# A change to a kernel

A Trainium2 kernel in Tile for eight cores. Each change is traced through the code before it is run; then its result is given, and at the end why.

## The inputs

From the reference program:

~~~python
kernel_name = 'mk_prb_d1_jaxref_r8_4fb7e9'
~~~

The reference program's inputs, by name, type and shape, before any split over the cores:

~~~text
L0_attn_x: bfloat16 [1, 2048, 128]
L0_attn_w_qkv: bfloat16 [3072, 128]
L0_attn_w_fproj: bfloat16 [64, 32]
L0_attn_b_fproj: bfloat16 [64]
L0_attn_w_out: bfloat16 [128, 1024]
L0_attn_b_out: bfloat16 [128]
L0_ffn_w_router: bfloat16 [8, 128]
L0_ffn_w_gate: bfloat16 [256, 128]
L0_ffn_w_down: bfloat16 [8, 128, 256]
~~~

## The kernel

This version passes the check below. Parts that the changes do not touch are left out, as marked.

~~~python
import numpy as np
import ml_dtypes
from concourse import mybir
import concourse.bass as bass
from concourse.libnrt import PhysicalAddress
from concourse.replica_groups import get_dma_mask_from_physical, logical_to_physical_core_id
F = mybir.ActivationFunctionType
A = mybir.AluOpType
AX = mybir.AxisListType
BF = mybir.dt.bfloat16
F32 = mybir.dt.float32
N = 2048
D = 128
NT = 16
HD = 64
NE = 8
# ... lines 17 to 21 left out
def _tables():
# ... lines 23 to 28 left out
    cs = np.stack([np.tile(cos, (2, 1)), np.tile(sin, (2, 1))], axis=1)
# ... lines 30 to 32 left out
    ident = np.eye(128)
    tri = np.triu(np.ones((128, 128)), 1)
    return cs.astype(bf), four.astype(bf), np.concatenate([ident, tri], axis=1).astype(bf)
def _peers(arm):
    first = arm.logical - arm.logical % 8
    phys = [logical_to_physical_core_id(first + r, arm.node_id_4) for r in range(8)]
    return arm.logical % 8, arm.pa.phys, phys
def kernel(tc, ins, outs):
# ... lines 41 to 57 left out
    with (
        tc.sbuf_pool(name="const", bufs=1) as cp,
        tc.sbuf_pool(name="work", bufs=2) as wk,
        tc.psum_pool(name="ps", bufs=2) as ps,
# ... lines 62 to 72 stand in the diff
        cm = cp.tile([128, 256], BF, name="cm")
        ident = cm[:, 0:128]
        tri = cm[:, 128:256]
        wqk = cp.tile([128, 3, D], BF, name="wqk")
        cs = cp.tile([128, 2, N], BF, name="cs")
# ... lines 78 to 83 left out
        wds = cp.tile([128, NE, 256], BF, name="wds")
# ... lines 85 to 117 left out
        vaug = cp.tile([128, NT, 2, 65], BF, name="vaug")
# ... lines 119 to 123 left out
        xn = cp.tile([128, 9, D], BF, name="xn")
        xnT = cp.tile([128, N], BF, name="xnT")
        fenc = cp.tile([128, N], BF, name="fenc")
        qT = cp.tile([128, N], BF, name="qT")
        kT = cp.tile([128, N], BF, name="kT")
        recvA = cp.tile([128, 8, 256], BF, name="recvA")
        recvB = cp.tile([128, 8, 544], BF, name="recvB")
# ... lines 131 to 133 left out
        base = cp.tile([128, 2, D], F32, name="base")
        woT = cp.tile([128, 8, D], BF, name="woT")
# ... lines 136 to 139 left out
        wdT = cp.tile([128, 2, NE, D], BF, name="wdT")
# ... lines 141 to 144 left out
        warm = cp.tile([128, 512], BF, name="warm")
# ... lines 146 to 155 left out
        def head_weights(tw):
            nc.scalar.copy(wT[:, 0:3, :], tw[:, 0:384].rearrange("p (j d) -> p j d", j=3))
            src = tw[:, 0:256].rearrange("p (g i two) -> p g i two", g=4, two=2)
            dst = wT[:, 3:5, :].rearrange("p j (h two i) -> p (j h) two i", h=2, two=2)
            nc.scalar.mul(dst[:, :, 0, :], src[:, :, :, 1], -1.0)
            nc.scalar.copy(dst[:, :, 1, :], src[:, :, :, 0])
        def rs(i0, i1):
            sl = slice(i0, i1)
# ... lines 164 to 166 left out
        def norm(i, eng):
            eng.tensor_scalar(
                xn[:, i, :], xt[:, i, :], mv[:, i, 0:1], rstd[:, i : i + 1], op0=A.subtract, op1=A.mult
            )
        def xtr_mm(dst, c):
            for j in range(4):
                nc.tensor.transpose(dst[:, 128 * j : 128 * j + 128], xn[:, 4 * c + j, :], ident)
        def fe_mm(dst, c):
            nc.tensor.matmul(dst, wft[:], four[:, 512 * c : 512 * c + 512], start=True, stop=True)
# ... lines 176 to 188 stand in the diff
            for j in range(4):
                i = 4 * c + j
                nc.tensor.matmul(
                    dst[:, 128 * j : 128 * j + 128], xnT[:, 128 * i : 128 * i + 128], wT[:, 2, :], start=True, stop=True
                )
        v_done = set()
# ... lines 195 to 206 stand in the diff
                acc = ep.tile([128, NT, D], F32, name="acc")
                w3 = ep.tile([128, 3, D], BF, name="w3")
                qt = ep.tile([128, 128], BF, name="qt")
                wor = ep.tile([128, 128], BF, name="wor")
                fo = ep.tile([128, NT, D], BF, name="fo")
                pe = ep.tile([128, 2, 1024], BF, name="pe")
                pT = ep.tile([128, NT, 128], BF, name="pT")
                on = ep.tile([128, 2, 64], BF, name="on")
                oT = ep.tile([128, 128], BF, name="oTx")
                sm = ep.tile([128, 8], F32, name="sm")
                ht = ep.tile([128, 2, 128], BF, name="ht")
                eg = ep.tile([128, 2, 128], F32, name="eg")
                ye = ep.tile([128, NE, D], F32, name="yx")
                nc.sync.dma_start(out=xa[:], in_=xv)
                with tc.For_i(0, NT, 1) as i:
                    row = bass.ds(i, 1)
                    nc.vector.tensor_copy(qt[:], xnT[:, bass.ds(i * 128, 128)])
                    ph = S[0][:, 0, 0:256].rearrange("p (a t) -> p a t", a=2)
# ... lines 225 to 248 left out
                with tc.For_i(0, 8, 1) as r:
                    nc.sync.dma_start(
                        out=w3[:],
                        in_=wqkv[:, :].rearrange("(j o) d -> o j d", j=3)[bass.ds(r * 128, 128), :, :],
                    )
                    tw = S[2][:].bitcast(BF)[:, 0, :]
                    for j in range(3):
# ... lines 256 to 266 stand in the diff
                        for h in range(2):
                            hs = slice(64 * h, 64 * h + 64)
                            for c in range(4):
                                nc.tensor.matmul(
                                    S[c // 2][:, c % 2, :], qt[hs, :], kT[hs, 512 * c : 512 * c + 512],
# ... lines 272 to 279 left out
                            for k in range(2):
                                nc.scalar.activation(
                                    pe[:, k, :], S[k][:].rearrange("p a b -> p (a b)"), F.Exp,
                                    bias=sm[:, 3:4], scale=0.125, accum_out=sm[:, 4 + k : 5 + k],
                                )
                            tp = S[2][:].bitcast(BF).rearrange("p a b -> p (a b)")
                            for t in range(NT):
                                nc.tensor.transpose(
                                    tp[:, 128 * t : 128 * t + 128], pe[:, t // 8, 128 * (t % 8) : 128 * (t % 8) + 128], ident
                                )
# ... lines 290 to 309 stand in the diff
            ) as cc,
            tc.manual_schedule(engines={PE, ACT, DVE, POOL}),
        ):
            sem_a, sem_r, sem_b, sem_x = cc.sems[0], cc.sems[1], cc.sems[2:5], cc.sems[5]
            def warmup(dst, n):
                for _ in range(n):
                    nc.tensor.matmul(dst, warm[:, 0:128], warm[:], start=True, stop=True)
            def bn(i):
                nc.vector.bn_stats(st[:, i, :], xt[:, i, :])
            def ag(i):
# ... lines 320 to 326 stand in the diff
                ag(i)
# ... lines 328 to 341 stand in the diff
            xtr_mm(tx, 0)
            bn(7)
            bn(8)
            nc.vector.tensor_copy(xnT[:, 0:512], tx[:, 0:512])
            for i in range(4, 9):
                ag(i)
# ... lines 348 to 432 stand in the diff
                    in0=ov[:, :, :, 0:64],
                    in1=rec.unsqueeze(3).to_broadcast([128, 2, n, 64]),
                    op=A.mult,
                )
                return on
            def guard(i0, n):
                rec = recall[:, i0 : i0 + n, :]
                ge = wk.tile([128, n, 2], F32, name=f"ge{n}")
                nc.vector.tensor_scalar(ge[:], rec, 1.0 / SAFE, None, op0=A.is_ge)
                nc.vector.scalar_tensor_tensor(
                    out=flags[:, i0 : i0 + n, :], in0=rec, scalar=SAFE, in1=ge[:], op0=A.is_le, op1=A.mult
# ... lines 444 to 504 stand in the diff
                            pp[:, 128 * u : 128 * u + 128],
                            recvA[:, r, 128 * u : 128 * u + 128],
                            woT[:, r, :],
# ... lines 508 to 513 left out
                for arm in tc.SwitchCoreId([POOL]):
                    me, here, phys = _peers(arm)
                    if me == 0:
                        nc.gpsimd.tensor_copy(resall[:, 0, :, :], res[:])
                        inc = sum(get_dma_mask_from_physical(phys[r], here).bit_count() for r in range(1, 8))
                        cc.wait_inc(sem_r, inc, acquire=[resall[:]])
                    else:
                        pa = PhysicalAddress.from_phys(phys[0], node_id=arm.node_id_4)
                        cc.remote_dma(
                            resall[:, me, :, :],
                            res[:],
                            remote_sem=sem_r,
                            pid=pa.pnc,
                            routing_id=pa.rid,
                            dma_engine_mask=get_dma_mask_from_physical(here, phys[0]),
                        )
                nc.sync.dma_start(out=ov_out[:, 0:12, :], in_=resall[:, 0:6, :, :].rearrange("p r j d -> p (r j) d"))
# ... lines 531 to 537 stand in the diff
                            pp[:, 128 * u : 128 * u + 128],
                            recvB[:, r, c0 + 128 * u : c0 + 128 * u + 128],
                            woT[:, r, :],
# ... lines 541 to 543 left out
                fo = wk.tile([128, n, D], BF, name=f"fo{n}")
                nc.vector.tensor_tensor(
                    out=fo[:],
                    in0=pp[:, 0 : 128 * n].rearrange("p (u d) -> p u d", u=n),
                    in1=resall[:].rearrange("p r j d -> p (r j) d")[:, i0 : i0 + n, :],
                    op=A.add,
                )
# ... lines 551 to 557 stand in the diff
                nc.vector.tensor_copy(wrT[:], tr[:, 0:8])
                nc.vector.tensor_copy(wgT[:], tr[:, 128:384])
            lg = cp.tile([128, NT, NE], F32, name="lg")
            mx = [cp.tile([128, NT], F32, name=f"m{k}") for k in range(2)]
            sel = cp.tile([128, NT, NE], BF, name="sel")
            eqs = [cp.tile([128, NT, NE], BF, name=f"eq{k}") for k in range(2)]
            rank = cp.tile([128, NE], BF, name="rank")
            for e in range(NE):
                nc.gpsimd.memset(rank[:, e : e + 1], float(NE - e))
            lg2 = cp.tile([128, NT, NE], F32, name="lg2")
            fmx = [cp.tile([128, NT], BF, name=f"fm{k}") for k in range(2)]
            def first_max(k, cur):
                eq, bc = eqs[k], [128, NT, NE]
                tt(eq[:], cur[:], mx[k][:].unsqueeze(2).to_broadcast(bc), A.is_ge)
                tt(eq[:], eq[:], rank[:].unsqueeze(1).to_broadcast(bc), A.mult)
# ... lines 573 to 579 stand in the diff
                    )
                nc.vector.tensor_copy(lg[:], pl[:, 0:128].rearrange("p (i e) -> p i e", e=NE))
            def r_first():
                nc.vector.tensor_reduce(mx[0][:], lg[:], axis=AX.X, op=A.max)
                tt(lgE[:], lg[:], mx[0][:].unsqueeze(2).to_broadcast([128, NT, NE]), A.subtract)
                first_max(0, lg)
            def r_second():
# ... lines 587 to 592 left out
            def r_sum():
                nc.gpsimd.tensor_tensor(out=sel[:], in0=eqs[0][:], in1=eqs[1][:], op=A.add)
                inc = cp.tile([128, NT, NE], BF, name="inc")
                nc.gpsimd.memset(inc[:, 0, :], 0.0)
                for i in range(1, NT):
                    nc.gpsimd.tensor_tensor(out=inc[:, i, :], in0=inc[:, i - 1, :], in1=sel[:, i - 1, :], op=A.add)
                tot = cp.tile([128, NE], BF, name="tot")
                nc.gpsimd.tensor_tensor(out=tot[:], in0=inc[:, NT - 1, :], in1=sel[:, NT - 1, :], op=A.add)
# ... lines 601 to 607 stand in the diff
                posn = cp.tile([128, NT, NE], F32, name="posn")
                nc.vector.tensor_tensor(
                    out=posn[:], in0=inc[:], in1=room[:].unsqueeze(1).to_broadcast([128, NT, NE]), op=A.add
                )
                nc.vector.scalar_tensor_tensor(
                    out=posn[:], in0=posn[:], scalar=float(CAP), in1=sel[:], op0=A.is_lt, op1=A.mult
# ... lines 614 to 623 left out
                nc.vector.tensor_tensor(
                    out=comb[:], in0=comb[:], in1=ksum[:].unsqueeze(2).to_broadcast([128, NT, NE]), op=A.mult
                )
            def f_wd(g):
# ... lines 628 to 636 stand in the diff
            sg = cp.tile([128, 512], F32, name="sg")
            hs = cp.tile([128, 512], F32, name="hs")
# ... lines 639 to 645 stand in the diff
                    )
# ... lines 647 to 654 stand in the diff
                    nc.vector.tensor_scalar(sg[:], sg[:], 1.0, None, op0=A.add)
                nc.vector.reciprocal(sg[:, sl], sg[:, sl])
                nc.gpsimd.tensor_tensor(
                    out=hT[:].rearrange("p a t -> p (a t)")[:, sl], in0=hs[:, sl], in1=sg[:, sl], op=A.mult
                )
            def f_own():
                nc.vector.tensor_copy(xo[:], xnT[:, bass.ds(vpid * 256, 256)])
# ... lines 662 to 828 stand in the diff
            nc.vector.tensor_reduce(low[:], pg[0:1, 0, 0:256], axis=AX.X, op=A.min)
            nc.vector.tensor_scalar(bad[:], low[:], 127.5, None, op0=A.is_lt)
        unsafe = nc.values_load(bad[0:1, 0:1], min_val=0, max_val=1)
        with tc.If(unsafe > 0):
            exact()
~~~

## The check

Each version is built for the chip and then run in the instruction-level simulator with its race detector on. The run must end, and the outputs must be finite and agree with the reference within bounds. A version can fail by a data race, a semaphore race, a deadlock, NaN or inf, wrong values, a read of memory that it has not written, or a refusal by the build. The simulator fills memory that was never written with NaN and refuses most reads of bytes that still belong to an earlier tile. Tile gives a tile its slot at its first write; tiles of one tag take their slots in the order in which the code first writes them, while other ready work may be reordered; a deadlock over slots is found when the kernel is built.

## Change 1, to the kernel above

~~~diff
--- before.py
+++ after.py
@@ -62,11 +62,11 @@
     ):
         nc.scalar.preload_act_table_set("natural_log_exp_and_others")
         S = [ps.tile([128, 2, 512], F32, tag=f"s{k}", bufs=1, name=f"s{k}") for k in range(3)]
-        O = ps.tile([128, 2, 512], F32, tag="o", bufs=1, name="o")
-        pick = [0]
+        O = ps.tile([128, 512], F32, tag="o", bufs=1, name="o")
+        X = ps.tile([128, 512], F32, tag="x", bufs=1, name="x")
+        bank = [X[:]]
         def slot(dt=F32):
-            t = S[pick[0]]
-            return t if dt == F32 else t[:].bitcast(dt)
+            return bank[0] if dt == F32 else bank[0].bitcast(dt)
         xt = cp.tile([128, 9, D], BF, name="xt")
         xb = cp.tile([128, 2, D], BF, name="xb")
         xv = x[0, :, :].rearrange("(p i) d -> p i d", i=NT)
@@ -176,13 +176,15 @@
         def proj(ps_ap, j, sl):
             nc.tensor.matmul(ps_ap, wT[:, j, :], xnT[:, sl], start=True, stop=True)
         def rope_u(c, j, dst):
-            sl = slice(512 * c, 512 * c + 512)
+            sl = slice(256 * c, 256 * c + 256)
             pa = slot()
-            proj(pa[:, 0, :], j, sl)
-            proj(pa[:, 1, :], 3 + j, sl)
-            t1 = wk.tile([128, 2, 512], BF, name="t1")
-            nc.vector.tensor_tensor(out=t1[:], in0=pa[:], in1=cs[:, :, sl], op=A.mult)
-            t3 = wk.tile([128, 512], BF, name="t3")
+            proj(pa[:, 0:256], j, sl)
+            proj(pa[:, 256:512], 3 + j, sl)
+            t1 = wk.tile([128, 2, 256], BF, name="t1")
+            nc.vector.tensor_tensor(
+                out=t1[:], in0=pa.rearrange("p (a c) -> p a c", a=2), in1=cs[:, :, sl], op=A.mult
+            )
+            t3 = wk.tile([128, 256], BF, name="t3")
             nc.vector.tensor_tensor(out=t3[:], in0=t1[:, 0, :], in1=fenc[:, sl], op=A.add)
             nc.vector.tensor_tensor(out=dst[:, sl], in0=t3[:], in1=t1[:, 1, :], op=A.add)
         def v_mm(dst, c):
@@ -195,12 +197,10 @@
         def v_out(src, c, copy):
             v_done.add(c)
             copy(vaug[:, 4 * c : 4 * c + 4, :, 0:64], src.rearrange("p (i h d) -> p i h d", i=4, h=2))
-        def vproj(*cs_):
+        def vproj(c):
             pv = slot()
-            for k, c in enumerate(cs_):
-                v_mm(pv[:, k, :], c)
-            for k, c in enumerate(cs_):
-                v_out(pv[:, k, :], c, nc.vector.tensor_copy)
+            v_mm(pv, c)
+            v_out(pv, c, nc.vector.tensor_copy)
         def exact():
             with tc.sbuf_pool(name="exact", bufs=1) as ep:
                 xa = ep.tile([128, NT, D], BF, name="xa")
@@ -256,11 +256,11 @@
                         nc.tensor.transpose(tw[:, 128 * j : 128 * j + 128], w3[:, j, :], ident)
                     head_weights(tw)
                     nc.vector.tensor_copy(wor[:], woT[:, bass.ds(r, 1), :].rearrange("p o d -> p (o d)"))
+                    bank[0] = X[:]
+                    for c in range(8):
+                        for j, dst in ((0, qT), (1, kT)):
+                            rope_u(c, j, dst)
                     for c in range(4):
-                        for j, dst in ((0, qT), (1, kT)):
-                            pick[0] = j
-                            rope_u(c, j, dst)
-                        pick[0] = 2
                         vproj(c)
                     with tc.For_i(0, N, 128) as q:
                         nc.vector.tensor_copy(qt[:], qT[:, bass.ds(q, 128)])
@@ -290,20 +290,21 @@
                             nc.vector.tensor_copy(pT[:].rearrange("p t q -> p (t q)"), tp)
                             for t in range(NT):
                                 nc.tensor.matmul(
-                                    O[:, 0, 0:64], pT[:, t, :], vaug[:, t, h, 0:64], start=(t == 0), stop=(t == NT - 1)
+                                    O[:, 0:64], pT[:, t, :], vaug[:, t, h, 0:64], start=(t == 0), stop=(t == NT - 1)
                                 )
                             nc.vector.tensor_tensor(out=sm[:, 6:7], in0=sm[:, 4:5], in1=sm[:, 5:6], op=A.add)
                             nc.vector.reciprocal(sm[:, 7:8], sm[:, 6:7])
-                            nc.vector.tensor_scalar(on[:, h, :], O[:, 0, 0:64], sm[:, 7:8], None, op0=A.mult)
+                            nc.vector.tensor_scalar(on[:, h, :], O[:, 0:64], sm[:, 7:8], None, op0=A.mult)
                         to = S[2][:].bitcast(BF)[:, 0, 0:128]
                         nc.tensor.transpose(to, on[:].rearrange("p h d -> p (h d)"), ident)
                         nc.vector.tensor_copy(oT[:], to)
-                        nc.tensor.matmul(O[:, 1, 0:128], oT[:], wor[:], start=True, stop=True)
+                        nc.tensor.matmul(X[:, 0:128], oT[:], wor[:], start=True, stop=True)
                         row = acc[:].rearrange("p i d -> p (i d)")[:, bass.ds(q, 128)]
-                        nc.vector.tensor_tensor(out=row, in0=row, in1=O[:, 1, 0:128], op=A.add)
+                        nc.vector.tensor_tensor(out=row, in0=row, in1=X[:, 0:128], op=A.add)
                 nc.vector.tensor_copy(fo[:], acc[:])
                 nc.sync.dma_start(out=out[0, :, :].rearrange("(p i) d -> p i d", i=NT), in_=fo[:])
-        BLOCKS = [(0, 4), (4, 4), (8, 4), (12, 2), (14, 1), (15, 1)]
+        BLOCKS = [(0, 3), (3, 3), (6, 3), (9, 3), (12, 2), (14, 1), (15, 1)]
+        NB = len(BLOCKS)
         with (
             tc.collective(
                 replica_groups=[list(range(8))], shared_outs=[recvA[:], recvB[:], resall[:], xnT[:, 1024:2048]], sems=6
@@ -320,7 +321,7 @@
                 nc.vector.bn_aggr(mv[:, i, :], st[:, i, :])
             def tt(out, in0, in1, op):
                 nc.vector.tensor_tensor(out=out, in0=in0, in1=in1, op=op)
-            warmup(O[:, 0, :], 8)
+            warmup(O[:], 8)
             for i in range(4):
                 bn(i)
             for i in range(4):
@@ -328,14 +329,13 @@
             rs(0, 4)
             for i in range(4, 7):
                 bn(i)
-            tw = slot(BF)[:, 0, :]
-            pick[0] = 1
-            x1 = slot(BF)
+            tw = S[0][:].bitcast(BF)[:, 0, :]
+            x1 = S[1][:].bitcast(BF)
             tx, tf = x1[:, 0, :], x1[:, 1, :]
             for j in range(3):
                 nc.tensor.transpose(tw[:, 128 * j : 128 * j + 128], wqk[:, j, :], ident)
             nc.tensor.transpose(tf[0:32, 0:64], wfs[:], ident[0:64, 0:64])
-            warmup(O[:, 0, :], 1)
+            warmup(O[:], 1)
             for i in range(4):
                 norm(i, nc.vector)
             head_weights(tw)
@@ -348,85 +348,94 @@
             for r in range(2):
                 nc.vector.tensor_copy(wft[0:32, 64 * r : 64 * r + 64], tf[0:32, 0:64])
             rs(4, 9)
-            pick[0] = 2
-            pb = slot()
-            pick[0] = 0
-            pa = slot()
+            pb = S[2]
+            pa = S[0]
             proj(pa[:, 0, :], 0, slice(0, 512))
             proj(pb[:, 0, :], 3, slice(0, 512))
             proj(pa[:, 1, :], 1, slice(0, 512))
             proj(pb[:, 1, :], 4, slice(0, 512))
-            fe_mm(O[:, 0, :], 0)
-            v_mm(O[:, 1, :], 0)
-            pick[0] = 1
-            x1 = slot()
+            fe_mm(O[:], 0)
+            v_mm(X[:], 0)
+            x1 = S[1]
             warmup(x1[:, 1, :], 4)
             qb = wk.tile([128, 512], BF, name="qb", bufs=1)
             kb = wk.tile([128, 512], BF, name="kb", bufs=1)
             nc.scalar.copy(qb[:], pb[:, 0, :])
             nc.scalar.copy(kb[:], pb[:, 1, :])
-            nc.scalar.copy(fenc[:, 0:512], O[:, 0, :])
-            v_out(O[:, 1, :], 0, nc.scalar.copy)
+            nc.scalar.copy(fenc[:, 0:512], O[:])
+            v_out(X[:], 0, nc.scalar.copy)
+            fe_mm(O[:], 1)
+            nc.scalar.copy(fenc[:, 512:1024], O[:])
             for i in range(6, 9):
                 norm(i, nc.gpsimd)
             c1, c2, c3 = (cp.tile([128, 512], BF, name=f"c{k}") for k in range(3))
             d1, d2, d3 = (cp.tile([128, 512], BF, name=f"d{k}") for k in range(3))
-            ka, kz = slice(0, 128), slice(128, 512)
-            tt(c1[:], pa[:, 0, :], cs[:, 0, 0:512], A.mult)
+            qa, qz, ka, kz = slice(0, 384), slice(384, 512), slice(0, 256), slice(256, 512)
+            tt(c1[:, qa], pa[:, 0, qa], cs[:, 0, qa], A.mult)
             tt(d1[:, ka], pa[:, 1, ka], cs[:, 0, ka], A.mult)
             for i in range(4, 6):
                 norm(i, nc.vector)
-            tt(c2[:], qb[:], cs[:, 1, 0:512], A.mult)
+            tt(c2[:, qa], qb[:, qa], cs[:, 1, qa], A.mult)
             tt(d2[:, ka], kb[:, ka], cs[:, 1, ka], A.mult)
-            tt(c3[:], c1[:], c2[:], A.add)
+            tt(c3[:, qa], c1[:, qa], c2[:, qa], A.add)
             tt(d3[:, ka], d1[:, ka], d2[:, ka], A.add)
-            tt(qT[:, 0:512], c3[:], fenc[:, 0:512], A.add)
+            tt(qT[:, qa], c3[:, qa], fenc[:, qa], A.add)
             tt(kT[:, ka], d3[:, ka], fenc[:, ka], A.add)
             tt(d1[:, kz], pa[:, 1, kz], cs[:, 0, kz], A.mult)
+            tt(c1[:, qz], pa[:, 0, qz], cs[:, 0, qz], A.mult)
             tx = x1[:].bitcast(BF)[:, 0, :]
             xtr_mm(tx, 1)
             nc.vector.tensor_copy(xnT[:, 512:1024], tx[:, 0:512])
             tt(d2[:, kz], kb[:, kz], cs[:, 1, kz], A.mult)
             tt(d3[:, kz], d1[:, kz], d2[:, kz], A.add)
             tt(kT[:, kz], d3[:, kz], fenc[:, kz], A.add)
-            def qk(b, t):
+            def rest_of_q():
+                tt(c2[:, qz], qb[:, qz], cs[:, 1, qz], A.mult)
+                tt(c3[:, qz], c1[:, qz], c2[:, qz], A.add)
+                tt(qT[:, qz], c3[:, qz], fenc[:, qz], A.add)
+            def pieces(n, t):
+                at, out = 0, []
+                while at < 4:
+                    kt, u = divmod(4 * t + at, n)
+                    m = min(n - u, 4 - at)
+                    out.append((at, kt, u, m))
+                    at += m
+                return out
+            def qk(j):
+                b, t = steps[j]
                 i0, n = BLOCKS[b]
-                k = 4 // n
-                s = slot()
-                for j in range(k):
+                s = S[(j + 2) % 3]
+                for c, kt, u, m in pieces(n, t):
                     for h in range(2):
-                        kt = k * t + j
                         nc.tensor.matmul(
-                            s[:, h, 128 * n * j : 128 * n * (j + 1)],
+                            s[:, h, 128 * c : 128 * (c + m)],
                             kT[64 * h : 64 * h + 64, 128 * kt : 128 * kt + 128],
-                            qT[64 * h : 64 * h + 64, 128 * i0 : 128 * (i0 + n)],
+                            qT[64 * h : 64 * h + 64, 128 * (i0 + u) : 128 * (i0 + u + m)],
                             start=True,
                             stop=True,
                         )
-                p = wk.tile([128, 2, 512], BF, name="p", bufs=14)
+                p = wk.tile([128, 2, 512], BF, name="p", bufs=16)
                 nc.scalar.activation(p[:], s[:], F.Exp, scale=0.125)
                 return p
-            def av(o, b, p, t):
+            def av(b, p, t):
                 i0, n = BLOCKS[b]
-                k = 4 // n
-                for j in range(k):
-                    kt = k * t + j
+                for c, kt, u0, m in pieces(n, t):
                     for h in range(2):
-                        for u in range(n):
-                            c = (j * n + u) * 128
+                        for u in range(u0, u0 + m):
+                            cc0 = 128 * (c + u - u0)
                             nc.tensor.matmul(
-                                o[:, h, 65 * u : 65 * u + 65],
-                                p[:, h, c : c + 128],
+                                O[:, 65 * (h * n + u) : 65 * (h * n + u) + 65],
+                                p[:, h, cc0 : cc0 + 128],
                                 vaug[:, kt, h, :],
-                                start=(kt == 0 and u == 0),
+                                start=(kt == 0 and u == 0 and h == 0),
                                 stop=(kt == NT - 1),
                                 skip_group_check=True,
                             )
-            def finish_dve(b, o):
+            def finish_dve(b):
                 i0, n = BLOCKS[b]
                 rec = recall[:, i0 : i0 + n, :].rearrange("p u h -> p h u")
                 on = wk.tile([128, n, 2, 64], BF, name=f"on{n}")
-                ov = o[:, :, 0 : 65 * n].rearrange("p h (u e) -> p h u e", e=65)
+                ov = O[:, 0 : 130 * n].rearrange("p (h u e) -> p h u e", h=2, e=65)
                 nc.vector.reciprocal(rec, ov[:, :, :, 64])
                 nc.vector.tensor_tensor(
                     out=on[:].rearrange("p u h d -> p h u d"),
@@ -444,61 +453,69 @@
                 )
             def finish_pe(b, on):
                 i0, n = BLOCKS[b]
-                to = slot(BF)[:, 0, :]
+                to = slot(BF)
                 for u in range(n):
                     nc.tensor.transpose(
                         to[:, 128 * u : 128 * u + 128], on[:, u, :, :].rearrange("p h d -> p (h d)"), ident
                     )
-                if b < 3:
-                    oT = wk.tile([128, 512], BF, name="oT")
+                if b < 4:
+                    oT = wk.tile([128, 384], BF, name="oT")
                     dst = oT[:]
                 else:
                     c0 = 128 * (i0 - 12)
                     dst = recvB[:, 0, c0 : c0 + 128 * n]
-                if b == len(BLOCKS) - 1:
+                if b == NB - 1:
                     guard(i0, n)
                 nc.vector.tensor_copy(dst, to[:, 0 : 128 * n])
-                if b == len(BLOCKS) - 2:
+                if b == NB - 2:
                     guard(0, i0 + n)
                 for arm in tc.SwitchCoreId([POOL]):
                     me, here, phys = _peers(arm)
-                    if b < 3:
-                        for half in range(2):
-                            to_r = 2 * b + half
+                    if b < 4:
+                        runs = {}
+                        for u in range(n):
+                            runs.setdefault((i0 + u) // 2, []).append(u)
+                        for to_r, us in runs.items():
+                            c0 = 128 * ((i0 + us[0]) % 2)
+                            src = oT[:, 128 * us[0] : 128 * us[-1] + 128]
+                            dst = recvA[:, me, c0 : c0 + 128 * len(us)]
                             if to_r == me:
-                                nc.gpsimd.tensor_copy(recvA[:, me, :], oT[:, 256 * half : 256 * half + 256])
-                                inc = sum(
-                                    get_dma_mask_from_physical(phys[r], here).bit_count() for r in range(8) if r != me
-                                )
-                                cc.wait_inc(sem_a, inc, acquire=[recvA[:]])
+                                nc.gpsimd.tensor_copy(dst, src)
+                                if us[-1] + i0 == 2 * me + 1:
+                                    inc = sum(
+                                        get_dma_mask_from_physical(phys[r], here).bit_count()
+                                        for r in range(8)
+                                        if r != me
+                                    )
+                                    cc.wait_inc(sem_a, inc * (1 if len(us) == 2 else 2), acquire=[recvA[:]])
                             else:
                                 pa = PhysicalAddress.from_phys(phys[to_r], node_id=arm.node_id_4)
                                 cc.remote_dma(
-                                    recvA[:, me, :],
-                                    oT[:, 256 * half : 256 * half + 256],
+                                    dst,
+                                    src,
                                     remote_sem=sem_a,
                                     pid=pa.pnc,
                                     routing_id=pa.rid,
                                     dma_engine_mask=get_dma_mask_from_physical(here, phys[to_r]),
                                 )
                     elif me == 0:
-                        c1 = 544 if b == len(BLOCKS) - 1 else c0 + 128 * n
+                        c1 = 544 if b == NB - 1 else c0 + 128 * n
                         inc = sum(get_dma_mask_from_physical(phys[r], here).bit_count() for r in range(1, 8))
-                        cc.wait_inc(sem_b[b - 3], inc, acquire=[recvB[:, :, c0:c1]])
+                        cc.wait_inc(sem_b[b - 4], inc, acquire=[recvB[:, :, c0:c1]])
                     else:
-                        c1 = 544 if b == len(BLOCKS) - 1 else c0 + 128 * n
+                        c1 = 544 if b == NB - 1 else c0 + 128 * n
                         pa = PhysicalAddress.from_phys(phys[0], node_id=arm.node_id_4)
                         cc.remote_dma(
                             recvB[:, me, c0:c1],
                             recvB[:, 0, c0:c1],
-                            remote_sem=sem_b[b - 3],
+                            remote_sem=sem_b[b - 4],
                             pid=pa.pnc,
                             routing_id=pa.rid,
                             dma_engine_mask=get_dma_mask_from_physical(here, phys[0]),
                         )
             ov_out = out[0, :, :].rearrange("(p i) d -> p i d", i=NT)
             def project_own():
-                pp = slot()[:, 0, :]
+                pp = slot()
                 for u in range(2):
                     for r in range(8):
                         nc.tensor.matmul(
@@ -531,7 +548,7 @@
             def project(b):
                 i0, n = BLOCKS[b]
                 c0 = 128 * (i0 - 12)
-                pp = slot()[:, 0, :]
+                pp = slot()
                 for u in range(n):
                     for r in range(8):
                         nc.tensor.matmul(
@@ -551,7 +568,7 @@
                 nc.sync.dma_start(out=ov_out[:, i0 : i0 + n, :], in_=fo[:])
             rt = {}
             def r_weights():
-                tr = slot(BF)[:, 0, :]
+                tr = slot(BF)
                 nc.tensor.transpose(tr[:, 0:8], wrs[:], ident[0:8, 0:8])
                 for a in range(2):
                     nc.tensor.transpose(tr[:, 128 + 128 * a : 256 + 128 * a], wgs[:, a, :], ident)
@@ -573,7 +590,7 @@
                 nc.vector.tensor_reduce(fmx[k][:], eq[:], axis=AX.X, op=A.max)
                 tt(eq[:], eq[:], fmx[k][:].unsqueeze(2).to_broadcast(bc), A.is_equal)
             def r_logits():
-                pl = slot()[:, 0, :]
+                pl = slot()
                 for i in range(NT):
                     nc.tensor.matmul(
                         pl[:, 8 * i : 8 * i + 8], xnT[:, 128 * i : 128 * i + 128], wrT[:], start=True, stop=True
@@ -601,7 +618,7 @@
                 rt["v"] = (tot, inc, sel)
             def r_place():
                 tot, inc, sel = rt["v"]
-                pq = slot()[:, 0, :]
+                pq = slot()
                 nc.tensor.matmul(pq[:, 0:8], tri, tot[:], start=True, stop=True)
                 room = cp.tile([128, NE], F32, name="room")
                 nc.vector.tensor_copy(room[:], pq[:, 0:8])
@@ -628,9 +645,9 @@
                 td = slot(BF)
                 for k in range(8):
                     a, e = k % 2, 4 * g + k // 2
-                    nc.tensor.transpose(td[:, 0, 128 * k : 128 * k + 128], wds[:, e, 128 * a : 128 * a + 128], ident)
+                    nc.tensor.transpose(td[:, 128 * k : 128 * k + 128], wds[:, e, 128 * a : 128 * a + 128], ident)
                 nc.vector.tensor_copy(
-                    wdT[:, :, 4 * g : 4 * g + 4, :], td[:, 0, :].rearrange("p (e a d) -> p a e d", a=2, d=128)
+                    wdT[:, :, 4 * g : 4 * g + 4, :], td.rearrange("p (e a d) -> p a e d", a=2, d=128)
                 )
             hT = cp.tile([128, 2, 256], BF, name="hT")
             co = cp.tile([128, 2, NE], F32, name="co")
@@ -639,7 +656,7 @@
             xo = cp.tile([128, 256], BF, name="xo")
             hid = []
             def f_hidden():
-                ph = slot()[:, 0, :]
+                ph = slot()
                 for a in range(2):
                     nc.tensor.matmul(
                         ph[:, 256 * a : 256 * a + 256], wgT[:, 128 * a : 128 * a + 128], xo[:], start=True, stop=True
@@ -647,8 +664,8 @@
                 hid.append(ph)
             def f_exp():
                 ph = hid[0]
-                nc.scalar.activation(sg[:], ph[:], F.Exp, scale=-1.0)
-                nc.vector.tensor_copy(hs[:], ph[:])
+                nc.scalar.activation(sg[:], ph, F.Exp, scale=-1.0)
+                nc.vector.tensor_copy(hs[:], ph)
             def f_silu(k):
                 sl = slice(128 * k, 128 * k + 128)
                 if k == 0:
@@ -662,167 +679,192 @@
                 nc.gpsimd.tensor_tensor(
                     out=base[:], in0=xb[:], in1=bo[:].unsqueeze(1).to_broadcast([128, 2, D]), op=A.add
                 )
-            def f_down(j):
-                if j == 0:
+            ye = [cp.tile([128, NE, D], F32, name=f"ye{j}") for j in range(2)]
+            def f_down(j, g):
+                if j == 0 and g == 0:
                     nc.vector.tensor_copy(co[:], comb[:, bass.ds(vpid * 2, 2), :])
                 py = slot()
-                for g in range(2):
-                    for a in range(2):
-                        nc.tensor.matmul(
-                            py[:, g, :],
-                            hT[:, a, 128 * j : 128 * j + 128],
-                            wdT[:, a, 4 * g : 4 * g + 4, :].rearrange("p e d -> p (e d)"),
-                            start=(a == 0),
-                            stop=(a == 1),
-                        )
-                ye = cp.tile([128, NE, D], F32, name=f"ye{j}")
+                for a in range(2):
+                    nc.tensor.matmul(
+                        py,
+                        hT[:, a, 128 * j : 128 * j + 128],
+                        wdT[:, a, 4 * g : 4 * g + 4, :].rearrange("p e d -> p (e d)"),
+                        start=(a == 0),
+                        stop=(a == 1),
+                    )
+                y = ye[j]
                 nc.vector.tensor_tensor(
-                    out=ye[:],
-                    in0=py[:].rearrange("p g (e d) -> p (g e) d", d=D),
-                    in1=co[:, j, :].unsqueeze(2).to_broadcast([128, NE, D]),
+                    out=y[:, 4 * g : 4 * g + 4, :],
+                    in0=py.rearrange("p (e d) -> p e d", d=D),
+                    in1=co[:, j, 4 * g : 4 * g + 4].unsqueeze(2).to_broadcast([128, 4, D]),
                     op=A.mult,
                 )
-                for n in (4, 2, 1):
-                    nc.gpsimd.tensor_tensor(out=ye[:, 0:n, :], in0=ye[:, 0:n, :], in1=ye[:, n : 2 * n, :], op=A.add)
-                nc.gpsimd.tensor_tensor(out=base[:, j, :], in0=base[:, j, :], in1=ye[:, 0, :], op=A.add)
+                if g == 1:
+                    for n in (4, 2, 1):
+                        nc.gpsimd.tensor_tensor(out=y[:, 0:n, :], in0=y[:, 0:n, :], in1=y[:, n : 2 * n, :], op=A.add)
+                    nc.gpsimd.tensor_tensor(out=base[:, j, :], in0=base[:, j, :], in1=y[:, 0, :], op=A.add)
             def wo():
-                tq = slot(BF)[:, 0, :]
+                tq = slot(BF)
                 for r in range(8):
                     nc.tensor.transpose(tq[:, 128 * r : 128 * r + 128], wos[:, r, :], ident)
-                nc.vector.tensor_copy(woT[:].rearrange("p r d -> p (r d)"), tq[:])
-            def fe_late():
+                nc.vector.tensor_copy(woT[:].rearrange("p r d -> p (r d)"), tq)
+            def fe_late(c):
                 pf = slot()
-                for k in range(2):
-                    fe_mm(pf[:, k, :], 2 + k)
-                nc.vector.tensor_copy(fenc[:, 1024:2048], pf[:].rearrange("p k c -> p (k c)"))
+                fe_mm(pf, c)
+                nc.vector.tensor_copy(fenc[:, 512 * c : 512 * c + 512], pf)
             mine = cp.tile([128, 128], BF, name="mine")
             def share():
-                pv = slot()
-                tm = pv[:].bitcast(BF)
-                v_mm(pv[:, 0, :], 1)
-                nc.tensor.transpose(tm[:, 1, 0:128], xn[:, 8, :], ident)
-                nc.vector.tensor_copy(mine[:], tm[:, 1, 0:128])
-                v_out(pv[:, 0, :], 1, nc.vector.tensor_copy)
+                tm = slot(BF)
+                nc.tensor.transpose(tm[:, 0:128], xn[:, 8, :], ident)
+                nc.vector.tensor_copy(mine[:], tm[:, 0:128])
                 every = xnT[:, 1024:2048].rearrange("p (r f) -> p r f", r=8)
                 n = cc.remote_dma_broadcast_einops(every, mine[:], remote_sem=sem_x, repeat="R p f -> S p R f")
                 cc.wait_inc(sem_x, n, acquire=[xnT[:, 1024:2048]])
-            steps = [(b, t) for h in range(2) for b in range(2) for t in range(8 * h, 8 * h + 8)]
-            steps += [(b, t) for b in range(2, len(BLOCKS)) for t in range(4 * BLOCKS[b][1])]
+            steps = [(b, t) for h in range(2) for b in range(2) for t in range(6 * h, 6 * h + 6)]
+            steps += [(b, t) for b in range(2, NB) for t in range(4 * BLOCKS[b][1])]
             where = {s: k for k, s in enumerate(steps)}
             av_order = sorted(steps)
             NS = len(steps)
-            aux = []
-            free = {}
-            def at(w, f):
-                free.setdefault(w, []).append(f)
-            def ax(w, f, hold=2, cost=0.53, then=()):
-                aux.append((w, f, hold, cost, then))
-            def rope_ax(w, c, j, dst):
-                ax(w, lambda: rope_u(c, j, dst))
-            rope_ax(0, 1, 0, qT)
-            ax(2, share, 2, 0.4)
-            ax(4, fe_late)
-            rope_ax(8, 2, 1, kT)
-            ax(10, lambda: vproj(2, 3))
-            ax(12, r_weights, 2, 0.15, ((1, f_own),))
-            rope_ax(14, 3, 1, kT)
-            ax(16, r_logits, 2, 0.5, ((1, r_first), (3, r_second), (5, r_sum)))
-            ax(18, f_hidden, 4, 0.3, ((1, f_exp), *((d, lambda k=k: f_silu(k)) for k, d in enumerate((3, 4, 10, 11)))))
-            rope_ax(20, 2, 0, qT)
-            ax(22, lambda: f_wd(0))
-            ax(24, lambda: f_wd(1))
-            ax(30, r_place, 2, 0.1)
-            rope_ax(36, 3, 0, qT)
-            ax(38, wo)
-            ax(40, lambda: f_down(0), 4, 1.05)
-            ax(44, lambda: f_down(1), 4, 1.05)
-            ax(55, project_own)
-            o_of, p_of, fins = {}, {}, []
-            state = {"qk": 0, "av": 0, "hold": 0}
-            free_at = [0, 1, 0]
-            def claim(g, until):
-                k = min(range(3), key=lambda k: free_at[k])
-                if free_at[k] > g:
-                    return False
-                pick[0] = k
-                free_at[k] = until
-                return True
-            def do_qk(g, force):
-                j = state["qk"]
-                if not claim(1000 if force else g, j + 1):
-                    return False
-                p_of[steps[j]] = qk(*steps[j])
-                state["qk"] = j + 1
-                return True
-            def filler():
-                for h in range(2):
-                    nc.tensor.matmul(
-                        O[:, h, 260:512], warm[:, 0:128], warm[:, 0:252], start=False, stop=True, skip_group_check=True
+            tm = {}
+            LAT = 220
+            pe, act, dve, xfree, ofree = 0, 0, 1500, 0, 0
+            mode = 0
+            end = []
+            p_of = {}
+            n_av = 0
+            units, chains = [], []
+            def ux(f, cost, evac, more=0, ready=lambda: 0, sets=None, then=None):
+                units.append((f, cost, evac, more, ready, sets, then))
+            def ch(f, cost, ready, sets=None, lat=0):
+                chains.append((f, cost, ready, sets, lat))
+            def ev(*names, lat=0):
+                return lambda: max(tm.get(n, 10**9) for n in names) + lat
+            def rope_x(c, j, dst, *ready):
+                ux(lambda: rope_u(c, j, dst), 270, 600, 650, ev(*ready) if ready else (lambda: 0))
+            rope_x(2, 1, kT)
+            rope_x(3, 1, kT)
+            ux(share, 66, 140, ready=lambda: 1000, sets=("share", 0))
+            ch(rest_of_q, 700, lambda: 0)
+            rope_x(2, 0, qT)
+            ux(lambda: vproj(1), 270, 600)
+            ux(lambda: fe_late(2), 270, 600)
+            ux(lambda: fe_late(3), 270, 600)
+            tm["x"] = 8500
+            rope_x(4, 1, kT, "x")
+            rope_x(5, 1, kT, "x")
+            ux(lambda: vproj(2), 270, 600, ready=ev("x"))
+            rope_x(6, 1, kT, "x")
+            rope_x(7, 1, kT, "x")
+            ux(lambda: vproj(3), 270, 600, ready=ev("x"))
+            ux(r_weights, 200, 500, sets=("rw", 0))
+            rope_x(3, 0, qT)
+            rope_x(4, 0, qT, "x")
+            ux(r_logits, 530, 200, ready=ev("x", "rw"), sets=("lg", 0))
+            ch(r_first, 1500, ev("lg"), "first")
+            ch(r_second, 1900, ev("first"), "second")
+            ch(r_sum, 0, ev("second"), "sum", 5500)
+            ch(f_own, 250, ev("x"), "own")
+            ux(f_hidden, 270, 600, ready=ev("own", "rw"), sets=("hid", 0), then=f_exp)
+            ch(lambda: f_silu(0), 1350, ev("hid"))
+            for k in range(1, 4):
+                ch(lambda k=k: f_silu(k), 870, ev("hid"), f"silu{k}", 700)
+            rope_x(5, 0, qT, "x")
+            ux(r_place, 30, 100, 2200, ready=ev("sum"), sets=("place", 0))
+            ux(lambda: f_wd(0), 530, 600, sets=("wd0", 0))
+            ux(lambda: f_wd(1), 530, 600, sets=("wd1", 0))
+            rope_x(6, 0, qT, "x")
+            rope_x(7, 0, qT, "x")
+            ux(wo, 530, 600, sets=("wo", 0))
+            for j in range(2):
+                for g in range(2):
+                    ux(lambda j=j, g=g: f_down(j, g), 530, 600, 80, ready=ev("place", "silu3", "wd0", "wd1"),
+                       sets=("down", 4500))
+            ux(project_own, 530, 400, ready=ev("down", "fin3", "wo"))
+            bank[0] = X[:]
+            log = []
+            def on_pe(cost, scores, at=0):
+                nonlocal pe, mode
+                pe = max(pe, at) + cost + (110 if mode != scores else 0)
+                mode = scores
+            def do_qk():
+                nonlocal act
+                j = len(end)
+                on_pe(265, 1, end[j - 3] + LAT if j > 2 else 0)
+                p_of[steps[j]] = qk(j)
+                act = max(act, pe + LAT) + 904
+                end.append(act)
+            def av_ready():
+                if n_av == NS:
+                    return 10**9
+                b, t = s = av_order[n_av]
+                if where[s] >= len(end) or any(kt // 4 not in v_done for _, kt, _, _ in pieces(BLOCKS[b][1], t)):
+                    return 10**9
+                return max(end[where[s]] + LAT, ofree if t == 0 else 0)
+            def do_av():
+                nonlocal n_av, dve, ofree
+                b, t = s = av_order[n_av]
+                on_pe(265, 0)
+                av(b, p_of.pop(s), t)
+                n_av += 1
+                if t == 4 * BLOCKS[b][1] - 1:
+                    on = finish_dve(b)
+                    dve = max(dve, pe + LAT) + 750
+                    ofree = dve + LAT
+                    units.insert(
+                        0, (lambda: finish_pe(b, on), 30 * 3, 350, 0, lambda at=ofree: at, (f"fin{b}", 3000), None)
                     )
-            def do_av(g):
-                b, t = s = av_order[state["av"]]
-                if t == 0:
-                    o_of[b] = O
-                av(o_of[b], b, p_of.pop(s), t)
-                state["av"] += 1
-                if t == 4 * BLOCKS[b][1] - 1:
-                    on = finish_dve(b, o_of[b])
-                    fins.append((g + 2, lambda b=b, on=on: finish_pe(b, on), 2, 0.27, ()))
-                    state["hold"] = g + 2
-            def av_ok(g):
-                if state["av"] >= NS:
-                    return False
-                s = av_order[state["av"]]
-                return where[s] < g and (s[0] > 2 or s[1] // 4 in v_done) and not (s[1] == 0 and g < state["hold"])
-            fe_mm(O[:, 0, :], 1)
-            nc.scalar.copy(fenc[:, 512:1024], O[:, 0, :])
-            pick[0] = 2
-            p_of[steps[0]] = qk(*steps[0])
-            pick[0] = 0
-            rope_u(1, 1, kT)
-            pick[0] = 1
-            p_of[steps[1]] = qk(*steps[1])
-            state["qk"] = 2
-            free_at[:] = [2, 2, 1]
-            for g in range(0, NS, 2):
-                while state["qk"] <= g + 2 and state["qk"] < NS:
-                    do_qk(g, True)
-                due = [q for q in (fins, aux) if q and q[0][0] <= g]
-                left = 1.07
-                unit = None
-                if due and claim(g + 1, g + 1 + due[0][0][2]):
-                    unit = due[0].pop(0)
-                    left -= unit[3]
-                def run(unit):
-                    unit[1]()
-                    for dw, f in unit[4]:
-                        at(g + dw, f)
-                first = state["av"] < NS and av_order[state["av"]][1] == 0
-                if unit and first:
-                    run(unit)
-                n = 0
-                while left > 0.25 and av_ok(g + 1):
-                    do_av(g + 1)
-                    left -= 0.265
-                    n += 1
-                if unit and not first:
-                    run(unit)
-                if n == 0 and not unit and g > 2:
-                    filler()
-                print("AV", g, state["av"], bool(unit))
-                for k in (g, g + 1):
-                    for f in free.pop(k, ()):
-                        f()
-            assert not aux, len(aux)
-            while state["av"] < NS:
-                do_av(NS)
-                while fins:
-                    pick[0] = (pick[0] + 1) % 3
-                    fins.pop(0)[1]()
-            for b in range(3, 6):
-                pick[0] = (pick[0] + 1) % 3
+            def do_unit(k):
+                nonlocal dve, xfree, act
+                f, cost, evac, more, ready, sets, then = units.pop(k)
+                f()
+                on_pe(cost, 0)
+                if then is f_exp:
+                    act = max(act, pe + LAT) + 478
+                    then()
+                    dve = max(dve, act + LAT)
+                dve = max(dve, pe + LAT) + evac
+                xfree = dve + LAT
+                dve += more
+                if sets:
+                    tm[sets[0]] = dve + LAT + sets[1]
+            def do_chain(k):
+                nonlocal dve
+                f, cost, ready, sets, lat = chains.pop(k)
+                f()
+                dve = max(dve, pe) + cost
+                if sets:
+                    tm[sets] = dve + lat
+            while len(end) < NS:
+                do_qk()
+                if len(end) < NS and len(end) > 1:
+                    do_qk()
+                due = end[-1] - LAT - 2 * 265
+                while True:
+                    for k, c in enumerate(chains):
+                        left = 99 if n_av == NS else 4 * BLOCKS[av_order[n_av][0]][1] - av_order[n_av][1]
+                        if c[2]() <= pe and dve <= pe + 100 and (left > 3 or c[1] == 0):
+                            do_chain(k)
+                            break
+                    k = next((k for k, u in enumerate(units) if u[4]() <= pe), None)
+                    fits = pe + 110 < due
+                    if fits and k is not None and xfree <= pe + 50 and dve <= pe + 700 and pe + units[k][1] < due + 150:
+                        log.append(("X", len(end), units[k][0].__name__, pe, dve))
+                        do_unit(k)
+                    elif pe + 265 < due + 50 and av_ready() <= pe + 50:
+                        do_av()
+                    elif pe + 400 < due:
+                        pe += 100
+                    else:
+                        break
+            while n_av < NS or any(u[0].__name__ != "project_own" for u in units):
+                if n_av < NS:
+                    do_av()
+                while units:
+                    do_unit(0)
+            for b in range(4, NB):
+                bank[0] = S[(b + 1) % 3][:, 0, :]
                 project(b)
-            pg = S[(pick[0] + 1) % 3]
+            pg = S[1]
             nc.tensor.matmul(pg[0:1, 0, 0:256], ones[:], recvB[:, :, 512:544], start=True, stop=True)
             low = cp.tile([1, 1], F32, name="low")
             bad = cp.tile([1, 1], mybir.dt.int32, name="bad")
~~~

### Trace

1. The diff, hunk by hunk.
   - PSUM: `O` shrinks from two banks to one and tag "x" adds `X`. `slot()` now returns `bank[0]`.
   - `rope_u` works on 256 columns (c in 0..7). `vproj` takes one c.
   - `exact()` uses `bank[0] = X[:]`, `O[:, 0:64]` and `X[:, 0:128]`.
   - `BLOCKS` becomes four blocks of 3, then 2, 1, 1. `NB` = 7.
   - Prologue: named `S[0..2]`, `O`, `X`. Q roping is split at column 384 and K at 256. A second `fe_mm` goes into `O`.
   - `pieces`, `qk(j)`, `av` and `finish_dve` are rewritten. "p" gets 16 bufs. One `start` per block in `O`.
   - `finish_pe`: runs per receiver, `sem_a` waited at inc or 2*inc, `sem_b[b - 4]`.
   - Helpers take one bank. `f_down(j, g)`, `fe_late(c)`, and `share` without V.
   - The fixed schedule is replaced by one computed from estimated times (`pe`, `act`, `dve`, `xfree`).

2. PSUM space. `S` has three tiles of [128, 2, 512] F32, 4 KiB each, hence 6 banks. `O` and `X` take one bank each, for 8 of 8. It fits exactly. "p" grows by 2 slots of 2 KiB, while oT, t1 and t3 shrink. The SBUF total cannot be formed from the printed lines, and the growth is small.

3. Does one `start` in `O` serve both heads? For n=3 the block uses 390 of 512 columns. `pieces(3, 0)` gives (0, kt 0, u 0, m 3), then (3, kt 1, u 0, m 1). The first matmul is kt=0, h=0, u=0 with `start`. The Trainium skill (PSUM) says such a matmul clears the bits of the whole bank in the quadrants it writes, and that a later one without the flag overwrites where the bit is clear. The other five column groups therefore overwrite first and then add. Block n=3 has 48 pairs in 12 steps, matching `4 * BLOCKS[b][1]`. For n=2 and n=1, kt=0 is also led by u=0, h=0. This closes on `start=(kt == 0 and u == 0 and h == 0)`.

4. Receiver runs. b=0 sends i 0,1 to core 0 and i 2 to core 1 (c0=0). b=1 sends i 3 to core 1 (c0=128) and 4,5 to core 2. b=2 sends 6,7 to core 3 and 8 to core 4. b=3 sends 9 to core 4 and 10,11 to core 5. Cores 1 and 4 get two transfers per sender and wait at `inc * 2`, which is only the full sum. The others get one and wait at `inc`. No partial sum is waited for. `sem_b[b - 4]` gives 0, 1, 2 for b = 4, 5, 6. This closes.

5. Which K columns exist before the scheduler starts? The prologue writes `kT[:, ka]` (0:256) and `kT[:, kz]` (256:512). The old line `rope_u(1, 1, kT)`, which wrote 512:1024, is gone. Its replacements are the queued units `rope_x(2, 1, kT)` for 512:768 and `rope_x(3, 1, kT)` for 768:1024. Both wait for the time model to pick them, and `do_qk` has no test that `kT` is ready. Is each issued in time? The loop has to be run.

6. First trip. `pe`=0, `dve`=1500, `xfree`=0, `mode`=0.
   - j=0: pe = 0+265+110 = 375. act = 595+904 = 1499. Only one score step, since `len(end) > 1` is false. due = 1499-220-530 = 749.
   - First unit: `dve <= pe + 700` is 1500 <= 1075, false.
   - av: 1719 <= 425, false. Idle: 775 < 749, false. Break.

7. Second trip.
   - j=1: pe=640, act=2403. j=2: pe=905, act=3307. due=2557.
   - Chain `rest_of_q`: 1500 <= 1005, false.
   - Unit `rope_x(2, 1, kT)`: 1015 < 2557, xfree 0, 1500 <= 1605, 1175 < 2707. It is issued. pe = 905+270+110 = 1285. dve = max(1500, 1505)+600 = 2105. xfree = 2325. dve = 2755.
   - Next unit `rope_x(3, 1, kT)` needs `xfree <= pe + 50`, that is pe >= 2275.
   - Idle takes pe through 1385, 1485, 1585 to 1685. There av(0,0) is ready (1719 <= 1735) and 1950 < 2607, so `do_av` sets pe=1950.
   - av(0,1) needs 2403+220 = 2623 <= pe+50. Idle: 2350 < 2557 gives 2050, 2450 gives 2150, 2550 gives 2250.
   - At pe=2250: xfree 2325 <= 2300 is false, av 2623 <= 2300 is false, and idle 2650 < 2557 is false. Break. The second K unit misses by 25.

8. Third trip. j=3: at = 1719, pe = 2250+265+110 = 2625. `len(end)` is 4, so j=4 follows at once, with nothing between. steps[3] = (0,3) and steps[4] = (0,4), because the first six steps are b=0, t=0..5.
   - j=3: `pieces(3, 3)`: 12 gives kt 4, m 3; 15 gives kt 5, m 1. Columns 512:768 were written by the first unit.
   - j=4: `pieces(3, 4)`: 16 gives kt 5, u 1, m 2; 18 gives kt 6, u 0, m 2. The matmul reads `kT[64 * h : 64 * h + 64, 128 * kt : 128 * kt + 128]` = columns 768:896.

9. Who writes `kT` 768:896 before j=4? Of the printed lines only `rope_u(3, 1, kT)` would, and it is still in `units`. Chains hold no K write. `exact()` comes after everything. The schedule is manual on PE and DVE, so code order is issue order. Tile orders a read after writes that precede it in code; here the write comes later, so it merely waits for the read. Left-out lines could only help by filling `kT`, and none printed does so. The suspicion stands: step 4 multiplies bytes that no one has written. The simulator holds NaN there.

10. Other places, briefly. `share` precedes every unit gated on "x" because the first ready unit is taken and 1000 < 8500. `fe_late(2)` and `fe_late(3)` precede the ropes of c >= 4 likewise. V is guarded by `v_done` in `av_ready` while `len(end) < NS`. The Q columns 384:768 of block 1 are unguarded like K, but their first reader is j=6, after the failure. The single-bank helpers stay within 512 F32 or 1024 BF columns.

11. Weighing. The PSUM packing and the receiver counts hold. The K read at j=4 is fixed at build time by arithmetic on constants, so it occurs on every schedule and every core. It comes before any output. The likely report is a read of never-written SBUF; a report of the resulting NaN is the near alternative.

Verdict before the run: it reads memory that it has not written, or goes out of bounds (chance of passing: 5 in 100).

### Result

The version read memory that it had not written, or went out of bounds.

~~~text
concourse.bass_interp.WorkerFailure: Worker process crashed during simulation: 1 (exit code 1), 2 (exit code 1), 3 (exit code 1), 4 (exit code 1), 5 (exit code 1), 6 (exit code 1), 7 (exit code 1), 8 (exit code 1)
Worker 1 raised RuntimeError: Attempt to read data for sbuf tensor kT_157 (id: 30) accessed memory that's uninitialized
(The other workers' errors are in this exception's `raised`, and on stderr.)
~~~

## Trying a fix

Steps 7 to 9 found it: `kT_157` is `kT`, whose columns 768:896 step 4 reads while `rope_x(3, 1, kT)` is still queued. Step 10's Q columns share the slip. `do_qk` needs a readiness record, as V has in `v_done`, that issues missing ropes first.

~~~diff
--- before.py
+++ after.py
@@ -188,4 +188,5 @@
             nc.vector.tensor_tensor(out=t3[:], in0=t1[:, 0, :], in1=fenc[:, sl], op=A.add)
             nc.vector.tensor_tensor(out=dst[:, sl], in0=t3[:], in1=t1[:, 1, :], op=A.add)
+            roped.update(((j, 2 * c), (j, 2 * c + 1)))
         def v_mm(dst, c):
             for j in range(4):
@@ -195,4 +196,5 @@
                 )
         v_done = set()
+        roped = {(1, i) for i in range(4)} | {(0, i) for i in range(3)}
         def v_out(src, c, copy):
             v_done.add(c)
@@ -394,4 +396,5 @@
                 tt(c3[:, qz], c1[:, qz], c2[:, qz], A.add)
                 tt(qT[:, qz], c3[:, qz], fenc[:, qz], A.add)
+                roped.add((0, 3))
             def pieces(n, t):
                 at, out = 0, []
@@ -790,4 +793,15 @@
                 nonlocal act
                 j = len(end)
+                b, t = steps[j]
+                i0, n = BLOCKS[b]
+                need = set()
+                for _, kt, u, m in pieces(n, t):
+                    need.add((1, kt))
+                    need.update((0, i0 + u + v) for v in range(m))
+                while not need <= roped:
+                    if (0, 3) in need - roped:
+                        do_chain(0)
+                    else:
+                        do_unit(next(k for k, w in enumerate(units) if w[4]() < 10**9))
                 on_pe(265, 1, end[j - 3] + LAT if j > 2 else 0)
                 p_of[steps[j]] = qk(j)
~~~

Every score step now follows the ropes of its K and Q columns in code order. Units are forced in list order, skipping any whose named prerequisite is absent, so `share` and `fe_late` still precede the later ropes. The forced units shift the computed schedule. Recounted through step 24, at most about ten `p` tiles wait, under 16 bufs. The later trips, with the router chains, and the final drain were not recounted; a fault hidden there is the main risk. Chance of passing: 73 in 100.

The patched version passed the check.

The run confirms the cause and that no second fault in the outputs followed; it was not run on a chip. The patch cures the fault and gives up part of the estimated order: a missing rope also pulls ahead earlier units not needed, such as `finish_pe` before `rope_x(4, 0, qT, "x")`. "at most about ten" is low: the same recount gives twelve after j=18. `f_own` is still gated by the 8500 estimate, with no test that `share` has been issued.

## Why change 1 failed

The rule comes from the code and the message: a read issued before its only writer has nothing to wait for. Before the change `rope_u(1, 1, kT)` stood ahead of the second score step, so these columns were always written first. On a chip (not run) the PE would multiply whatever bytes SBUF held and `p` would be wrong, so the harm is real.

The trace in hindsight. The forecast was right, and by the real cause. Steps 7 and 8 decided it; recounted, 375, 1499, 905, 3307, 2557, 1285, 2325, 1950, 2250 and 2625 all hold, and so do the kt 5 and kt 6 pieces.

Step 4 is false where it says "The others get one". Cores 0, 2, 3 and 5 get one; cores 6 and 7 get none from the blocks with `b < 4`, whose last row tile is 11. Nothing in the verdict rests on it.

The result settles step 9's doubt about left-out lines filling `kT`, and shows that the refusal came as an uninitialized read rather than as NaN. Step 10's unguarded Q columns are guarded in the patched version.

To carry over. When a fixed emission order is replaced by one computed from estimated times, check that the writers of every consumer's columns come before it in code order. An explicit readiness test before every issue, as the patched `do_qk` has for K and Q, ensures it whatever the estimates; without one, and where no fixed place or list order ensures it, the estimates have to be run.
